# A change to a kernel

A Trainium2 kernel in raw Bass for eight cores. Each change is traced through the code before it is run; then its result is given, and at the end why.

## The inputs

From the reference program:

~~~python
kernel_name = 'mk_macaron_d1_jaxref_1024_54a90f'
def setup_inputs(seed: int = 0):
    np.random.seed(seed)
    _w = jnp.asarray
    def _L0_attn_setup():
        import jax, jax.numpy as jnp
        import numpy as np
        D_IN = 1024
        D_ATT = 1024
        D_OUT = 1024
        N, S = (8, 4096)
        key = jax.random.key(seed)
        ks = jax.random.split(key, 5)
        sc_in = 1.0 / np.sqrt(D_IN)
        sc_att = 1.0 / np.sqrt(D_ATT)
        return {'x': jax.random.normal(ks[0], (N, S, D_IN), dtype=jnp.float32), 'Wq': jax.random.normal(ks[1], (D_IN, D_ATT), dtype=jnp.float32) * sc_in, 'bq': jnp.zeros((D_ATT,), dtype=jnp.float32), 'Wk': jax.random.normal(ks[2], (D_IN, D_ATT), dtype=jnp.float32) * sc_in, 'bk': jnp.zeros((D_ATT,), dtype=jnp.float32), 'Wv': jax.random.normal(ks[3], (D_IN, D_ATT), dtype=jnp.float32) * sc_in, 'bv': jnp.zeros((D_ATT,), dtype=jnp.float32), 'Wo': jax.random.normal(ks[4], (D_ATT, D_OUT), dtype=jnp.float32) * sc_att, 'bo': jnp.zeros((D_OUT,), dtype=jnp.float32)}
    _L0_attn_in = _L0_attn_setup()
    def _L0_ffn_setup():
        import jax, jax.numpy as jnp
        import numpy as np
        D_MODEL = 1024
        key = jax.random.key(seed)
        k_x, k_w, k_a1, k_a2 = jax.random.split(key, 4)
        x = jax.random.normal(k_x, (4, 2048, D_MODEL), dtype=jnp.float32)
        weight = jax.random.normal(k_w, (D_MODEL, D_MODEL), dtype=jnp.float32) * 0.02
        aux_weight1 = jax.random.normal(k_a1, (D_MODEL, D_MODEL), dtype=jnp.float32) * 0.02
        aux_weight2 = jax.random.normal(k_a2, (D_MODEL, D_MODEL), dtype=jnp.float32) * 0.02
        bias = jnp.zeros((D_MODEL,), dtype=jnp.float32)
        return {'x': x, 'weight': weight, 'aux_weight1': aux_weight1, 'aux_weight2': aux_weight2, 'bias': bias}
    _L0_ffn_in = _L0_ffn_setup()
    _d = {
        "L0_attn_x": _L0_attn_in["x"],
        "L0_attn_Wq": _L0_attn_in["Wq"],
        "L0_attn_bq": _L0_attn_in["bq"],
        "L0_attn_Wk": _L0_attn_in["Wk"],
        "L0_attn_bk": _L0_attn_in["bk"],
        "L0_attn_Wv": _L0_attn_in["Wv"],
        "L0_attn_bv": _L0_attn_in["bv"],
        "L0_attn_Wo": _L0_attn_in["Wo"],
        "L0_attn_bo": _L0_attn_in["bo"],
        "L0_ffn_weight": _L0_ffn_in["weight"],
        "L0_ffn_aux_weight1": _L0_ffn_in["aux_weight1"],
        "L0_ffn_aux_weight2": _L0_ffn_in["aux_weight2"],
        "L0_ffn_bias": _L0_ffn_in["bias"],
    }
    _x0 = _d["L0_attn_x"]
    _d["L0_attn_x"] = jax.random.normal(jax.random.fold_in(jax.random.key(seed), 1), (32, 2048, 1024), dtype=_x0.dtype)
    del _x0
    return _d
~~~

## The kernel

This version passes the check below. Parts that the changes do not touch are left out, as marked.

~~~python
import numpy as np
import concourse.bass as bass
import concourse.mybir as mybir
from concourse.bass_utils import run_bass_kernel_spmd
F32 = mybir.dt.float32
BF16 = mybir.dt.bfloat16
AF = mybir.ActivationFunctionType
ALU = mybir.AluOpType
AX = mybir.AxisListType
NCORES = 8
SEQ_PER_CORE = 4
S_LEN = 2048
D = 1024
TILE = 512
NT = SEQ_PER_CORE * S_LEN // TILE
NB = 4 * NT
TPS = S_LEN // TILE
NCH = D // 128
NPE = 6
def build_program():
    nc = bass.Bass("TRN2", target_bir_lowering=False)
    x_d = nc.dram_tensor("x", [SEQ_PER_CORE * S_LEN, D], F32, kind="ExternalInput").ap()
    wt_d = nc.dram_tensor("Wt", [D, D], F32, kind="ExternalInput").ap()
    a1_d = nc.dram_tensor("A1", [D, D], F32, kind="ExternalInput").ap()
    a2_d = nc.dram_tensor("A2", [D, D], F32, kind="ExternalInput").ap()
    wq_d = nc.dram_tensor("Wq", [D, D], F32, kind="ExternalInput").ap()
    wk_d = nc.dram_tensor("Wk", [D, D], F32, kind="ExternalInput").ap()
    wv_d = nc.dram_tensor("Wv", [D, D], F32, kind="ExternalInput").ap()
    wo_d = nc.dram_tensor("Wo", [D, D], F32, kind="ExternalInput").ap()
    bcol_d = {n: nc.dram_tensor(n, [128, NCH], F32, kind="ExternalInput").ap() for n in ("bq", "bk", "bv")}
    brow_d = {n: nc.dram_tensor(n, [D], F32, kind="ExternalInput").ap() for n in ("bo", "bfn")}
    ibf_d = nc.dram_tensor("Ibf", [128, 128], BF16, kind="ExternalInput").ap()
    out_d = nc.dram_tensor("out", [SEQ_PER_CORE * S_LEN, D], F32, kind="ExternalOutput").ap()
    y1sp = nc.dram_tensor("y1sp", [NT, 128, 4 * D], F32, kind="Internal").ap()
    u2sp = nc.dram_tensor("u2sp", [NT, 128, 4 * D], BF16, kind="Internal").ap()
    def sb(name, cols, dt=F32):
        return nc.alloc_sbuf_tensor(name, [128, cols], dt).ap()
    Mb = sb("Mb", NCH * D, BF16)
    W1 = sb("W1", NCH * D, BF16)
    W2 = sb("W2", NCH * D, BF16)
    W3 = sb("W3", NCH * D, BF16)
    XR = [sb(f"xr{i}", 4 * D) for i in range(3)]
    BF, BO = sb("BF", D), sb("BO", D)
    Tr = [sb(f"tr{i}", D) for i in range(4)]
    U = [sb(f"u{i}", D, BF16) for i in range(4)]
    UF = [sb(f"uf{i}", D, BF16) for i in range(4)]
    U2F = [sb(f"u2f{i}", 4 * D, BF16) for i in range(2)]
    ER = [sb(f"er{i}", TILE) for i in range(4)]
    RR = [sb(f"rr{i}", TILE) for i in range(4)]
    W4 = sb("W4", NCH * D, BF16)
    ibf = sb("ibf", 128, BF16)
    bcol = {n: sb(n + "_s", NCH) for n in ("bq", "bk", "bv")}
    KsumP, KVP = sb("KsumP", NCH * NT), sb("KVP", NCH * NT)
    Ksum, KV = sb("Ksum", NCH * SEQ_PER_CORE), sb("KV", NCH * SEQ_PER_CORE)
# ... lines 55 to 58 left out
    nb = [sb(f"nb{i}", 1) for i in range(4)]
    c_mhalf, c_eps6 = sb("c_mhalf", 1), sb("c_eps6", 1)
    Ab = [W1[:, 4 * D * i: 4 * D * i + 4 * D] for i in range(2)]
    Tf = [W2.bitcast(F32)[:, D * i: D * i + D] for i in range(4)]
    PP = [nc.alloc_psum_tensor(f"pp{i}", [128, D], F32).ap() for i in range(4)]
    HB = [PP[i // 2][:, 512 * (i % 2): 512 * (i % 2) + 512] for i in range(8)]
    psT = [HB[6 + i].bitcast(BF16) for i in range(2)]
    sem = nc.alloc_semaphore
    s_ibf, s_bcol, s_bf, s_bo = sem("s_ibf"), sem("s_bcol"), sem("s_bf"), sem("s_bo")
    s_w1 = [[sem(f"s_w1_{h}_{c}") for c in range(NCH)] for h in range(3)]
    s_a2 = [sem(f"s_a2_{c}") for c in range(NCH)]
    s_wk, s_wv, s_wq, s_wo = sem("s_wk"), sem("s_wv"), sem("s_wq"), sem("s_wo")
    s_x = [sem(f"s_x{i}") for i in range(3)]
    s_y1st = [sem(f"s_y1st{i}") for i in range(3)]
    s_u2st = [sem(f"s_u2st{i}") for i in range(2)]
    s_y1ld = [sem(f"s_y1ld{i}") for i in range(3)]
    s_u2ld = [sem(f"s_u2ld{i}") for i in range(2)]
    s_out = [sem(f"s_out{i}") for i in range(3)]
    s_u1t = [sem(f"s_u1t{i}") for i in range(4)]
    s_u2t = [sem(f"s_u2t{i}") for i in range(4)]
    s_u3t = [sem(f"s_u3t{i}") for i in range(4)]
    p_pt, p_m, p_t1, p_f1, p_k, p_v = (sem(n) for n in ("p_pt", "p_m", "p_t1", "p_f1", "p_k", "p_v"))
    p_q, p_o, p_f2 = (sem(n) for n in ("p_q", "p_o", "p_f2"))
    a_nb = sem("a_nb")
    a_pt, a_m, a_t1, a_th1, a_n2, a_kr = (sem(n) for n in ("a_pt", "a_m", "a_t1", "a_th1", "a_n2", "a_kr"))
    a_q, a_ln, a_w, a_g, a_th2 = (sem(n) for n in ("a_q", "a_ln", "a_w", "a_g", "a_th2"))
    v_pt, v_m = sem("v_pt"), sem("v_m")
    v_const, v_s1, v_n1, v_b1, v_y1, v_s2, v_kv, v_sum = (
        sem(n) for n in ("v_const", "v_s1", "v_n1", "v_b1", "v_y1", "v_s2", "v_kv", "v_sum"))
    v_qf, v_V, v_bo, v_y2, v_s3, v_bf, v_out = (
        sem(n) for n in ("v_qf", "v_V", "v_bo", "v_y2", "v_s3", "v_bf", "v_out"))
    g_r1, g_r2, g_n3 = sem("g_r1"), sem("g_r2"), sem("g_n3")
    def yslot(k):
        return (k + 1) % 3
    OPAIR = [PP[3], PP[2], PP[1], PP[3]]
    def qbank(k, c):
        return HB[(0, 1, 6, 7, 2, 3, 4, 5)[c] if k == 0 else (1, 4, 6, 2, 4, 7, 1, 6)[c]]
    def fpair(k, q):
        return PP[(0, 1, 1, 0)[q] if k + 1 < NT else q]
    def U1BUF(b):
        return U[b] if b < 4 else U[b % 2]
# ... lines 100 to 103 left out
    def kbank(c):
        return PP[1 + c % 2][:, 0:512]
    def vbank(c):
        return PP[1 + c % 2][:, 512:1024]
    def sync_program(s):
# ... lines 109 to 121 left out
        load_x(1)
        s.wait_ge(s_wv, 16)
        load_x(2)
        s.dma_start(out=BO, in_=brow_d["bo"].partition_broadcast(128)).then_inc(s_bo, 16)
        for k in range(NT):
            s.wait_ge(v_y1, 4 * (k + 1))
            s.dma_start(out=y1sp[k], in_=XR[k % 3]).then_inc(s_y1st[k % 3], 16)
            for q in range(4):
                s.wait_ge(s_u2t[q], 16 * (k + 1))
            s.dma_start(out=u2sp[k], in_=U2F[k % 2]).then_inc(s_u2st[k % 2], 16)
            if k + 3 < NT:
                s.wait_ge(s_y1st[k % 3], 16 * (k // 3 + 1))
                s.wait_ge(a_n2, 4 * (k + 1))
                load_x(k + 3)
        def load_y1(k):
            s.dma_start(out=XR[yslot(k)], in_=y1sp[k]).then_inc(s_y1ld[yslot(k)], 16)
        def load_u2(k):
            s.dma_start(out=U2F[k % 2], in_=u2sp[k]).then_inc(s_u2ld[k % 2], 16)
        for i in range(3):
            s.wait_ge(s_y1st[i], 16 * ((NT + 2 - i) // 3))
        for i in range(2):
            s.wait_ge(s_u2st[i], 16 * (NT // 2))
        s.wait_ge(a_n2, NB)
        load_y1(0)
        load_y1(1)
        s.wait_ge(p_v, 8 * (NT - 1))
        load_u2(0)
        s.wait_ge(p_v, 8 * NT)
        load_u2(1)
        for k in range(NT + 1):
            if k + 2 < NT:
                s.wait_ge(p_q, 8 * (k + 1))
                load_u2(k + 2)
            if k >= 1:
                for sb_ in range(4):
                    b = 4 * (k - 1) + sb_
                    s.wait_ge(v_out, b + 1)
                    s.dma_start(out=out_d[128 * b:128 * b + 128, :],
                                in_=XR[yslot(k - 1)][:, D * sb_: D * sb_ + D]).then_inc(s_out[yslot(k - 1)], 16)
            if k + 2 < NT:
                if k >= 1:
                    s.wait_ge(s_out[yslot(k - 1)], 64 * ((k - 1) // 3 + 1))
                load_y1(k + 2)
        for i in range(3):
            s.wait_ge(s_out[yslot(i)], 64 * ((NT + 2 - i) // 3))
    def gpsimd_program(g):
        def load_chunk(dst, src, c, done, lo=0, hi=D):
            g.dma_start(out=dst[:, D * c + lo: D * c + hi], in_=src[128 * c: 128 * c + 128, lo:hi]).then_inc(done, 16)
# ... lines 170 to 237 left out
    def tensor_program(t):
# ... lines 239 to 261 left out
        for c in range(NCH):
            t.wait_ge(s_a2[c], 16)
            for m in range(4):
# ... lines 265 to 268 left out
                    ins = m_matmul(m, h, c, HB[2 * m + h])
                if c == NCH - 1:
                    ins.then_inc(p_m, 1)
        def block_matmul(pair, lhs, lcols, rhs):
            for h in range(2):
                for c in range(NCH):
                    ins = t.matmul(out=pair[:, 512 * h: 512 * h + 512], lhsT=lhs[:, lcols(c): lcols(c) + 128],
                                   rhs=rhs[:, D * c + 512 * h: D * c + 512 * h + 512],
                                   start=(c == 0), stop=(c == NCH - 1))
            return ins
        def chunk_matmul(bank, w, c, fm):
            for d in range(NCH):
                ins = t.matmul(out=bank, lhsT=w[:, D * d + 128 * c: D * d + 128 * c + 128],
                               rhs=fm[:, TILE * d: TILE * d + TILE], start=(d == 0), stop=(d == NCH - 1))
            return ins
        def ffn1(b):
            if b >= NPE + 2:
                t.wait_ge(v_b1, b - 1)
# ... lines 287 to 307 left out
        def k_chunk(k, c):
            if c == 0:
                for q in range(4):
                    t.wait_ge(s_u2t[q], 16 * (k + 1))
            n = 8 * k + c
            if n >= 2:
                t.wait_ge(a_kr, n - 1)
            else:
                t.wait_ge(v_b1, 4 + n)
            chunk_matmul(kbank(c), W1, c, U2F[k % 2]).then_inc(p_k, 1)
        def v_chunk(k, c):
            n = 8 * k + c
            if n >= 2:
                t.wait_ge(v_kv, n - 1)
            chunk_matmul(vbank(c), W2, c, U2F[k % 2]).then_inc(p_v, 1)
# ... lines 323 to 357 left out
        u1_transpose(5)
        for b in range(3, NPE):
            ffn1(b)
        t.wait_ge(s_wk, 16)
        for j in range(NB):
            k, q = j // 4, j % 4
            k_chunk(k, 2 * q)
            if j == 0:
                t.wait_ge(s_wv, 16)
            v_chunk(k, 2 * q)
            if j + 6 < NB:
                ffn1(j + 6)
            k_chunk(k, 2 * q + 1)
            v_chunk(k, 2 * q + 1)
        t.wait_ge(s_wq, 16 * NCH)
        def q_chunk(k, c):
            if c == 0:
                t.wait_ge(s_u2ld[k % 2], 16 * (k // 2 + 1))
            if k >= 1:
                if c == 0:
                    if k == 1:
                        t.wait_ge(a_q, 2)
                    else:
                        t.wait_ge(v_bf, 4 * (k - 1))
                elif c == 1:
                    t.wait_ge(v_bo, 4 * (k - 1) + 2)
                elif c in (2, 5):
                    t.wait_ge(v_bo, 4 * k)
                elif c == 3:
                    t.wait_ge(v_bo, 4 * (k - 1) + 3)
                elif c == 4:
                    t.wait_ge(a_q, 8 * k + 2)
                elif c == 6:
                    t.wait_ge(v_bf, 4 * (k - 1) + 1)
                else:
                    t.wait_ge(a_q, 8 * k + 3)
            elif c < 4:
                t.wait_ge(v_b1, NB)
            elif c == 4:
                t.wait_ge(a_kr, 8 * NT - 1)
            elif c == 5:
                t.wait_ge(v_kv, 8 * NT - 1)
            elif c == 6:
                t.wait_ge(a_kr, 8 * NT)
            else:
                t.wait_ge(v_kv, 8 * NT)
            chunk_matmul(qbank(k, c), W3, c, U2F[k % 2]).then_inc(p_q, 1)
        def o_block(k, q):
            if q == 0:
                if k == 0:
                    t.wait_ge(s_wo, 16 * NCH)
                t.wait_ge(a_q, 8 * k + (4 if k == 0 else 8))
            elif q == 1:
                t.wait_ge(a_q, 8 * k + (8 if k == 0 else 5))
                if k >= 1:
                    t.wait_ge(v_bo, 4 * (k - 1) + 2)
            elif q == 2:
                if k == 0:
                    t.wait_ge(a_q, 6)
                else:
                    t.wait_ge(v_bf, 4 * (k - 1) + 3)
            else:
                t.wait_ge(v_bo, 4 * k + 1)
            for h in range(2):
                for c in range(NCH):
                    if q == 0 and h == 0:
                        t.wait_ge(v_V, 8 * k + c + 1)
                    ins = t.matmul(out=OPAIR[q][:, 512 * h: 512 * h + 512],
                                   lhsT=Ab[k % 2][:, TILE * c + 128 * q: TILE * c + 128 * q + 128],
                                   rhs=W4[:, D * c + 512 * h: D * c + 512 * h + 512],
                                   start=(c == 0), stop=(c == NCH - 1))
            ins.then_inc(p_o, 1)
        def ffn2(k, q):
            b = 4 * k + q
            if q == 0:
                if k >= 1:
                    t.wait_ge(v_bf, 4 * k)
                if k + 1 < NT:
                    t.wait_ge(a_q, 8 * (k + 1) + 1)
            elif k + 1 == NT:
                t.wait_ge(v_bo, 4 * k + (3, 2, 4)[q - 1])
            elif q == 1:
                t.wait_ge(a_q, 8 * (k + 1) + 4)
            elif q == 2:
                t.wait_ge(v_bf, b)
            else:
                t.wait_ge(a_q, 8 * (k + 1) + 7)
            t.wait_ge(s_u3t[q], 16 * (k + 1))
            block_matmul(fpair(k, q), UF[b % 4], lambda c: 128 * c, Mb).then_inc(p_f2, 1)
        for k in range(NT):
            q_chunk(k, 0)
            q_chunk(k, 1)
            q_chunk(k, 2)
            if k >= 1:
                ffn2(k - 1, 0)
            q_chunk(k, 3)
            q_chunk(k, 4)
            q_chunk(k, 5)
            q_chunk(k, 6)
            if k >= 1:
                ffn2(k - 1, 1)
            q_chunk(k, 7)
            if k >= 1:
                ffn2(k - 1, 2)
                ffn2(k - 1, 3)
            o_block(k, 0)
            o_block(k, 1)
            o_block(k, 2)
# ... lines 466 to 468 left out
    def scalar_program(a):
# ... lines 470 to 474 left out
        def u1_turn(b):
            a.wait_ge(v_n1, b + 1)
            a.wait_ge(p_f1, b - 3)
            a.dma_start(out=UF[b % 4].rearrange("p (c t) -> p c t", t=128), in_=U1BUF(b),
                        transpose=True).then_inc(s_u1t[b % 4], 16)
# ... lines 480 to 482 left out
        def m_out(m):
            a.wait_ge(p_m, m + 1)
            a.activation(out=Mb[:, D * m: D * m + D], in_=PP[(m - 4) % 3], func=AF.Copy).then_inc(a_m, 1)
# ... lines 486 to 490 left out
        def tanh1(b):
            a.wait_ge(v_b1, b + 1)
            a.activation(out=Tr[b % 4], in_=Tr[b % 4], func=AF.Tanh).then_inc(a_th1, 1)
        def norm2(b):
            a.wait_ge(g_r2, b + 1)
            if b >= 2:
                a.wait_ge(s_u2t[(b - 2) % 4], 16 * ((b - 2) // 4 + 1))
            else:
                a.wait_ge(p_t1, b + 3)
            a.activation(out=nb[b % 4], in_=rs[2][b % 4][:, 2:3], func=AF.Copy,
                         scale=rs[2][b % 4][:, 1:2]).then_inc(a_nb, 1)
            a.wait_ge(a_nb, b + 1)
            a.activation(out=U[2 + b % 2], in_=XR[(b // 4) % 3][:, D * (b % 4): D * (b % 4) + D], func=AF.Identity,
                         bias=nb[b % 4], scale=rs[2][b % 4][:, 1:2]).then_inc(a_n2, 1)
        def u2_turn(b):
            k = b // 4
            a.wait_ge(a_n2, b + 1)
            if k >= 2 and b % 4 == 0:
                a.wait_ge(p_v, 8 * (k - 1))
                a.wait_ge(s_u2st[k % 2], 16 * (k // 2))
            fm = U2F[k % 2].rearrange("p (c t) -> p c t", t=TILE)
            a.dma_start(out=fm[:, :, 128 * (b % 4): 128 * (b % 4) + 128], in_=U[2 + b % 2],
                        transpose=True).then_inc(s_u2t[b % 4], 16)
        def k_out(k, c):
            n = 8 * k + c
            a.wait_ge(p_k, n + 1)
            if n >= 4:
                a.wait_ge(v_kv, n - 3)
            a.activation(out=ER[n % 4], in_=kbank(c), func=AF.Exp, bias=bcol["bk"][:, c:c + 1], scale=1.0)
            a.activation(out=RR[n % 4], in_=kbank(c), func=AF.Relu, bias=bcol["bk"][:, c:c + 1],
                         scale=1.0).then_inc(a_kr, 1)
        m_out(4)
        m_out(5)
# ... lines 524 to 546 left out
        u1_turn(7)
        norm2(4)
        u2_turn(4)
        a.wait_ge(s_bcol, 48)
        for j in range(NB):
            k, q = j // 4, j % 4
            k_out(k, 2 * q)
            if j + 8 < NB:
                u1_turn(j + 8)
            if j + 5 < NB:
                norm2(j + 5)
            if j + 6 < NB:
                tanh1(j + 6)
            k_out(k, 2 * q + 1)
            if j + 5 < NB:
                u2_turn(j + 5)
        a.wait_ge(v_sum, SEQ_PER_CORE)
        def q_out(k, c):
            n = 8 * k + c
            a.wait_ge(p_q, n + 1)
            if n >= 4:
                a.wait_ge(v_V, n - 3)
            else:
                a.wait_ge(v_kv, 8 * NT)
            a.activation(out=ER[n % 4], in_=qbank(k, c), func=AF.Exp, bias=bcol["bq"][:, c:c + 1], scale=1.0)
            a.activation(out=RR[n % 4], in_=qbank(k, c), func=AF.Relu, bias=bcol["bq"][:, c:c + 1],
                         scale=1.0).then_inc(a_q, 1)
        def den_ln(k, c):
            n = 8 * k + c
            i = NCH * (k // TPS) + c
            a.wait_ge(v_qf, n + 1)
            a.activation(out=RR[n % 4], in_=ER[n % 4], func=AF.Ln, bias=c_eps6,
                         scale=Ksum[:, i:i + 1]).then_inc(a_ln, 1)
        def den_inv(k, c):
            n = 8 * k + c
            a.wait_ge(a_ln, n + 1)
            a.activation(out=RR[n % 4], in_=RR[n % 4], func=AF.Exp, scale=-1.0).then_inc(a_w, 1)
        def gelu(k, q):
            b = 4 * k + q
            a.wait_ge(v_bo, b + 1)
            a.activation(out=Tr[b % 4], in_=Tr[b % 4], func=AF.Gelu_apprx_tanh).then_inc(a_g, 1)
        def tanh2(k, q):
            b = 4 * k + q
            a.wait_ge(v_bf, b + 1)
            a.activation(out=Tf[q], in_=Tf[q], func=AF.Tanh).then_inc(a_th2, 1)
        def u3_turn(b):
            a.wait_ge(g_n3, b + 1)
            a.wait_ge(p_f1, NB)
            if b >= 4:
                a.wait_ge(p_f2, b - 3)
            a.dma_start(out=UF[b % 4].rearrange("p (c t) -> p c t", t=128), in_=U[b % 4],
                        transpose=True).then_inc(s_u3t[b % 4], 16)
        for k in range(NT):
            q_out(k, 0)
            q_out(k, 1)
            den_ln(k, 0)
# ... lines 603 to 628 left out
            den_inv(k, 7)
            if k >= 1:
                tanh2(k - 1, 0)
            gelu(k, 0)
            if k >= 1:
                tanh2(k - 1, 1)
                tanh2(k - 1, 2)
                tanh2(k - 1, 3)
            gelu(k, 1)
            gelu(k, 2)
            u3_turn(4 * k + 0)
            gelu(k, 3)
        for q in range(1, 4):
            u3_turn(4 * (NT - 1) + q)
        for q in range(4):
            tanh2(NT - 1, q)
    def vector_program(v):
        v.memset(c_mhalf, -0.5)
        v.memset(c_eps6, 1e-6).then_inc(v_const, 1)
        for h in range(2):
            for m in range(1, NCH, 2):
                v.wait_ge(p_pt, 8 * h + m + 1)
                v.tensor_copy(out=W4[:, D * m + 512 * h: D * m + 512 * h + 512], in_=HB[m]).then_inc(v_pt, 1)
        def moments(rows, w, m):
            v.bn_stats(out=w[:, 0:6], in_=rows[:, 0:512])
# ... lines 654 to 658 left out
        def yrows(b):
            return XR[yslot(b // 4)][:, D * (b % 4): D * (b % 4) + D]
        def stats1(b):
            if b % 4 == 0:
                v.wait_ge(s_x[(b // 4) % 3], 16 * (b // 12 + 1))
            v.wait_ge(v_s1, b)
            moments(xrows(b), bst[0], mv[1][b % 4])
            v.drain()
            v.tensor_scalar(out=rs[1][b % 4][:, 0:1], in0=mv[1][b % 4][:, 1:2], scalar1=1e-5, scalar2=None,
                            op0=ALU.add).then_inc(v_s1, 1)
        def norm1(b):
            v.wait_ge(g_r1, b + 1)
            if b >= NPE + 2:
                v.wait_ge(s_u1t[(b - 2) % 4], turned1(b - 2))
            elif b >= 6:
                v.wait_ge(p_t1, b - 1)
            elif b >= 4:
                v.wait_ge(p_t1, b - 3)
            v.tensor_scalar(out=U1BUF(b), in0=xrows(b), scalar1=mv[1][b % 4][:, 0:1], scalar2=rs[1][b % 4][:, 1:2],
                            op0=ALU.subtract, op1=ALU.mult).then_inc(v_n1, 1)
        def bias1(b):
            v.wait_ge(p_f1, b + 1)
            v.tensor_tensor(out=Tr[b % 4], in0=F1PAIR(b), in1=BF, op=ALU.add).then_inc(v_b1, 1)
        def resid1(b):
            v.wait_ge(a_th1, b + 1)
            v.scalar_tensor_tensor(out=xrows(b), in0=Tr[b % 4], scalar=0.5, in1=xrows(b),
                                   op0=ALU.mult, op1=ALU.add).then_inc(v_y1, 1)
        def stats2(b):
            if b >= 4:
                v.wait_ge(a_n2, b - 3)
            v.wait_ge(v_y1, b + 1)
            v.wait_ge(v_s2, b)
            moments(xrows(b), bst[1], mv[2][b % 4])
            v.drain()
            v.tensor_scalar(out=rs[2][b % 4][:, 2:3], in0=mv[2][b % 4][:, 0:1], scalar1=-1.0, scalar2=None, op0=ALU.mult)
            v.tensor_scalar(out=rs[2][b % 4][:, 0:1], in0=mv[2][b % 4][:, 1:2], scalar1=1e-5, scalar2=None,
                            op0=ALU.add).then_inc(v_s2, 1)
        def k_feature(k, c):
            n = 8 * k + c
            v.wait_ge(a_kr, n + 1)
            v.scalar_tensor_tensor(out=ER[n % 4], in0=ER[n % 4], scalar=1.0, in1=RR[n % 4],
                                   op0=ALU.min, op1=ALU.add, accum_out=KsumP[:, n:n + 1])
            v.drain()
        def kv_product(k, c):
            n = 8 * k + c
            v.wait_ge(p_v, n + 1)
            v.scalar_tensor_tensor(out=RR[n % 4], in0=vbank(c), scalar=1.0, in1=ER[n % 4],
                                   op0=ALU.mult, op1=ALU.mult, accum_out=KVP[:, n:n + 1]).then_inc(v_kv, 1)
        def sequence_sums(i):
            w = NCH * TPS
            Ks, KVs = Ksum[:, NCH * i: NCH * i + NCH], KV[:, NCH * i: NCH * i + NCH]
# ... lines 710 to 755 left out
        norm1(7)
        stats2(5)
        stats1(8)
        for j in range(NB):
            k, q = j // 4, j % 4
            if j + 8 < NB:
                norm1(j + 8)
            k_feature(k, 2 * q)
            kv_product(k, 2 * q)
            if j + 6 < NB:
                bias1(j + 6)
            if j + 9 < NB:
                stats1(j + 9)
            if j + 6 < NB:
                resid1(j + 6)
            k_feature(k, 2 * q + 1)
            kv_product(k, 2 * q + 1)
            if j + 6 < NB:
                stats2(j + 6)
            if j % 16 == 15:
                sequence_sums(j // 16)
        v.wait_ge(v_sum, SEQ_PER_CORE)
        v.wait_ge(s_bo, 16)
        def q_feature(k, c):
            n = 8 * k + c
            v.wait_ge(a_q, n + 1)
            v.scalar_tensor_tensor(out=ER[n % 4], in0=ER[n % 4], scalar=1.0, in1=RR[n % 4],
                                   op0=ALU.min, op1=ALU.add).then_inc(v_qf, 1)
        def attend(k, c):
            n = 8 * k + c
            i = NCH * (k // TPS) + c
            v.wait_ge(a_w, n + 1)
            if k >= 2 and c == 0:
                v.wait_ge(p_o, 4 * (k - 1))
            v.scalar_tensor_tensor(out=Ab[k % 2][:, TILE * c: TILE * c + TILE], in0=ER[n % 4], scalar=KV[:, i:i + 1],
                                   in1=RR[n % 4], op0=ALU.mult, op1=ALU.mult).then_inc(v_V, 1)
        def bias_o(k, q):
            b = 4 * k + q
            v.wait_ge(p_o, b + 1)
            v.tensor_tensor(out=Tr[b % 4], in0=OPAIR[q], in1=BO, op=ALU.add).then_inc(v_bo, 1)
        def resid2(k, q):
            b = 4 * k + q
            if q == 0:
                v.wait_ge(s_y1ld[yslot(k)], 16 * (k // 3 + 1))
            v.wait_ge(a_g, b + 1)
            v.tensor_tensor(out=yrows(b), in0=yrows(b), in1=Tr[b % 4], op=ALU.add).then_inc(v_y2, 1)
        def stats3(b):
            if b >= 4:
                v.wait_ge(g_n3, b - 3)
            v.wait_ge(v_y2, b + 1)
            v.wait_ge(v_s3, b)
            moments(yrows(b), bst[b % 2], mv[2][b % 4]).then_inc(v_s3, 1)
        def bias_f(k, q):
            b = 4 * k + q
            v.wait_ge(p_f2, b + 1)
            if k >= 1:
                v.wait_ge(v_out, b - 3)
            v.tensor_tensor(out=Tf[q], in0=fpair(k, q), in1=BF, op=ALU.add).then_inc(v_bf, 1)
        def resid3(b):
            v.wait_ge(a_th2, b + 1)
            v.wait_ge(g_n3, b + 1)
            v.scalar_tensor_tensor(out=yrows(b), in0=Tf[b % 4], scalar=0.5, in1=yrows(b),
                                   op0=ALU.mult, op1=ALU.add).then_inc(v_out, 1)
        for k in range(NT):
            q_feature(k, 0)
            if k >= 1:
                stats3(4 * (k - 1) + 2)
# ... lines 823 to 850 left out
            if k >= 1:
                bias_f(k - 1, 2)
                bias_f(k - 1, 3)
            bias_o(k, 0)
            if k >= 1:
                resid3(4 * (k - 1) + 0)
            resid2(k, 0)
# ... lines 858 to 861 left out
            resid2(k, 1)
            resid2(k, 2)
            stats3(4 * k + 1)
        stats3(NB - 2)
        resid2(NT - 1, 3)
        stats3(NB - 1)
        resid3(NB - 7)
        resid3(NB - 6)
        resid3(NB - 5)
        for q in range(4):
            bias_f(NT - 1, q)
            if q >= 1:
                resid3(NB - 5 + q)
        resid3(NB - 1)
    with nc.Block() as block:
        block.sync(sync_program)
        block.gpsimd(gpsimd_program)
# ... lines 879 to 882 left out
def kernel(L0_attn_x, L0_attn_Wq, L0_attn_bq, L0_attn_Wk, L0_attn_bk,
# ... lines 884 to 891 left out
    W = np.asarray(L0_ffn_weight, np.float32)
# ... lines 893 to 917 left out
~~~

## The check

Each version is built for the chip and then run in the instruction-level simulator with its race detector on. The run must end, and the outputs must be finite and agree with the reference within bounds. A version can fail by a data race, a semaphore race, a deadlock, NaN or inf, wrong values, a read of memory that it has not written, or a refusal by the build. The simulator fills memory that was never written with NaN and refuses most reads of bytes that still belong to an earlier tile.

## Change 1, to the kernel above

~~~diff
--- before.py
+++ after.py
@@ -17,6 +17,7 @@
 TPS = S_LEN // TILE
 NCH = D // 128
 NPE = 6
+KLATE = 8 * NT - 8
 def build_program():
     nc = bass.Bass("TRN2", target_bir_lowering=False)
     x_d = nc.dram_tensor("x", [SEQ_PER_CORE * S_LEN, D], F32, kind="ExternalInput").ap()
@@ -59,6 +60,7 @@
     nb = [sb(f"nb{i}", 1) for i in range(4)]
     c_mhalf, c_eps6 = sb("c_mhalf", 1), sb("c_eps6", 1)
     Ab = [W1[:, 4 * D * i: 4 * D * i + 4 * D] for i in range(2)]
+    Q0F = [Tr[i].bitcast(BF16) for i in range(2)]
     Tf = [W2.bitcast(F32)[:, D * i: D * i + D] for i in range(4)]
     PP = [nc.alloc_psum_tensor(f"pp{i}", [128, D], F32).ap() for i in range(4)]
     HB = [PP[i // 2][:, 512 * (i % 2): 512 * (i % 2) + 512] for i in range(8)]
@@ -72,27 +74,34 @@
     s_y1st = [sem(f"s_y1st{i}") for i in range(3)]
     s_u2st = [sem(f"s_u2st{i}") for i in range(2)]
     s_y1ld = [sem(f"s_y1ld{i}") for i in range(3)]
+    s_q0f = sem("s_q0f")
     s_u2ld = [sem(f"s_u2ld{i}") for i in range(2)]
     s_out = [sem(f"s_out{i}") for i in range(3)]
     s_u1t = [sem(f"s_u1t{i}") for i in range(4)]
     s_u2t = [sem(f"s_u2t{i}") for i in range(4)]
     s_u3t = [sem(f"s_u3t{i}") for i in range(4)]
     p_pt, p_m, p_t1, p_f1, p_k, p_v = (sem(n) for n in ("p_pt", "p_m", "p_t1", "p_f1", "p_k", "p_v"))
-    p_q, p_o, p_f2 = (sem(n) for n in ("p_q", "p_o", "p_f2"))
+    p_q, p_o, p_f2, p_last = (sem(n) for n in ("p_q", "p_o", "p_f2", "p_last"))
     a_nb = sem("a_nb")
     a_pt, a_m, a_t1, a_th1, a_n2, a_kr = (sem(n) for n in ("a_pt", "a_m", "a_t1", "a_th1", "a_n2", "a_kr"))
     a_q, a_ln, a_w, a_g, a_th2 = (sem(n) for n in ("a_q", "a_ln", "a_w", "a_g", "a_th2"))
     v_pt, v_m = sem("v_pt"), sem("v_m")
     v_const, v_s1, v_n1, v_b1, v_y1, v_s2, v_kv, v_sum = (
         sem(n) for n in ("v_const", "v_s1", "v_n1", "v_b1", "v_y1", "v_s2", "v_kv", "v_sum"))
-    v_qf, v_V, v_bo, v_y2, v_s3, v_bf, v_out = (
-        sem(n) for n in ("v_qf", "v_V", "v_bo", "v_y2", "v_s3", "v_bf", "v_out"))
+    v_qf, v_V, v_bo, v_y2, v_s3, v_bf, v_out, v_last = (
+        sem(n) for n in ("v_qf", "v_V", "v_bo", "v_y2", "v_s3", "v_bf", "v_out", "v_last"))
     g_r1, g_r2, g_n3 = sem("g_r1"), sem("g_r2"), sem("g_n3")
     def yslot(k):
         return (k + 1) % 3
     OPAIR = [PP[3], PP[2], PP[1], PP[3]]
     def qbank(k, c):
-        return HB[(0, 1, 6, 7, 2, 3, 4, 5)[c] if k == 0 else (1, 4, 6, 2, 4, 7, 1, 6)[c]]
+        return HB[(0, 1, 6, 7)[c % 4] if k == 0 else (1, 4, 6, 2, 4, 7, 1, 6)[c]]
+    def attended(k):
+        return U2F[0] if k == 0 else Ab[k % 2]
+    def kslot(n):
+        return n % 4 if n < KLATE else n % 2
+    def qslot(n):
+        return 2 + n % 2 if n < NCH else n % 4
     def fpair(k, q):
         return PP[(0, 1, 1, 0)[q] if k + 1 < NT else q]
     def U1BUF(b):
@@ -126,6 +135,10 @@
         for k in range(NT):
             s.wait_ge(v_y1, 4 * (k + 1))
             s.dma_start(out=y1sp[k], in_=XR[k % 3]).then_inc(s_y1st[k % 3], 16)
+            if k == NT - 1:
+                s.wait_ge(s_u2st[0], 16)
+                for i in range(2):
+                    s.dma_start(out=Q0F[i], in_=u2sp[0][:, 2 * D * i: 2 * D * i + 2 * D]).then_inc(s_q0f, 16)
             for q in range(4):
                 s.wait_ge(s_u2t[q], 16 * (k + 1))
             s.dma_start(out=u2sp[k], in_=U2F[k % 2]).then_inc(s_u2st[k % 2], 16)
@@ -144,26 +157,34 @@
         s.wait_ge(a_n2, NB)
         load_y1(0)
         load_y1(1)
-        s.wait_ge(p_v, 8 * (NT - 1))
-        load_u2(0)
         s.wait_ge(p_v, 8 * NT)
         load_u2(1)
         for k in range(NT + 1):
             if k + 2 < NT:
-                s.wait_ge(p_q, 8 * (k + 1))
+                if k == 0:
+                    s.wait_ge(p_o, 4)
+                else:
+                    s.wait_ge(p_q, 8 * (k + 1))
                 load_u2(k + 2)
             if k >= 1:
                 for sb_ in range(4):
                     b = 4 * (k - 1) + sb_
-                    s.wait_ge(v_out, b + 1)
-                    s.dma_start(out=out_d[128 * b:128 * b + 128, :],
-                                in_=XR[yslot(k - 1)][:, D * sb_: D * sb_ + D]).then_inc(s_out[yslot(k - 1)], 16)
+                    if b < NB - 1:
+                        s.wait_ge(v_out, b + 1)
+                        s.dma_start(out=out_d[128 * b:128 * b + 128, :],
+                                    in_=XR[yslot(k - 1)][:, D * sb_: D * sb_ + D]).then_inc(s_out[yslot(k - 1)], 16)
+                    else:
+                        for h in range(2):
+                            s.wait_ge(v_last, h + 1)
+                            s.dma_start(out=out_d[128 * b:128 * b + 128, 512 * h: 512 * h + 512],
+                                        in_=XR[yslot(k - 1)][:, D * sb_ + 512 * h: D * sb_ + 512 * h + 512],
+                                        ).then_inc(s_out[yslot(k - 1)], 16)
             if k + 2 < NT:
                 if k >= 1:
                     s.wait_ge(s_out[yslot(k - 1)], 64 * ((k - 1) // 3 + 1))
                 load_y1(k + 2)
         for i in range(3):
-            s.wait_ge(s_out[yslot(i)], 64 * ((NT + 2 - i) // 3))
+            s.wait_ge(s_out[yslot(i)], 64 * ((NT + 2 - i) // 3) + (16 if yslot(i) == yslot(NT - 1) else 0))
     def gpsimd_program(g):
         def load_chunk(dst, src, c, done, lo=0, hi=D):
             g.dma_start(out=dst[:, D * c + lo: D * c + hi], in_=src[128 * c: 128 * c + 128, lo:hi]).then_inc(done, 16)
@@ -269,13 +290,6 @@
                     ins = m_matmul(m, h, c, HB[2 * m + h])
                 if c == NCH - 1:
                     ins.then_inc(p_m, 1)
-        def block_matmul(pair, lhs, lcols, rhs):
-            for h in range(2):
-                for c in range(NCH):
-                    ins = t.matmul(out=pair[:, 512 * h: 512 * h + 512], lhsT=lhs[:, lcols(c): lcols(c) + 128],
-                                   rhs=rhs[:, D * c + 512 * h: D * c + 512 * h + 512],
-                                   start=(c == 0), stop=(c == NCH - 1))
-            return ins
         def chunk_matmul(bank, w, c, fm):
             for d in range(NCH):
                 ins = t.matmul(out=bank, lhsT=w[:, D * d + 128 * c: D * d + 128 * c + 128],
@@ -358,25 +372,16 @@
         u1_transpose(5)
         for b in range(3, NPE):
             ffn1(b)
-        t.wait_ge(s_wk, 16)
-        for j in range(NB):
-            k, q = j // 4, j % 4
-            k_chunk(k, 2 * q)
-            if j == 0:
-                t.wait_ge(s_wv, 16)
-            v_chunk(k, 2 * q)
-            if j + 6 < NB:
-                ffn1(j + 6)
-            k_chunk(k, 2 * q + 1)
-            v_chunk(k, 2 * q + 1)
-        t.wait_ge(s_wq, 16 * NCH)
         def q_chunk(k, c):
             if c == 0:
-                t.wait_ge(s_u2ld[k % 2], 16 * (k // 2 + 1))
+                if k == 0:
+                    t.wait_ge(s_q0f, 32)
+                else:
+                    t.wait_ge(s_u2ld[k % 2], 16 * ((k + 1) // 2))
             if k >= 1:
                 if c == 0:
                     if k == 1:
-                        t.wait_ge(a_q, 2)
+                        t.wait_ge(a_q, 6)
                     else:
                         t.wait_ge(v_bf, 4 * (k - 1))
                 elif c == 1:
@@ -393,28 +398,30 @@
                     t.wait_ge(a_q, 8 * k + 3)
             elif c < 4:
                 t.wait_ge(v_b1, NB)
-            elif c == 4:
-                t.wait_ge(a_kr, 8 * NT - 1)
-            elif c == 5:
-                t.wait_ge(v_kv, 8 * NT - 1)
-            elif c == 6:
-                t.wait_ge(a_kr, 8 * NT)
             else:
-                t.wait_ge(v_kv, 8 * NT)
-            chunk_matmul(qbank(k, c), W3, c, U2F[k % 2]).then_inc(p_q, 1)
+                t.wait_ge(a_q, c - 3)
+            if k == 0:
+                for d in range(NCH):
+                    ins = t.matmul(out=qbank(k, c), lhsT=W3[:, D * d + 128 * c: D * d + 128 * c + 128],
+                                   rhs=Q0F[d // 4][:, TILE * (d % 4): TILE * (d % 4) + TILE],
+                                   start=(d == 0), stop=(d == NCH - 1))
+                ins.then_inc(p_q, 1)
+            else:
+                chunk_matmul(qbank(k, c), W3, c, U2F[k % 2]).then_inc(p_q, 1)
         def o_block(k, q):
             if q == 0:
                 if k == 0:
                     t.wait_ge(s_wo, 16 * NCH)
-                t.wait_ge(a_q, 8 * k + (4 if k == 0 else 8))
+                t.wait_ge(a_q, 8 * k + 8)
             elif q == 1:
-                t.wait_ge(a_q, 8 * k + (8 if k == 0 else 5))
-                if k >= 1:
+                if k == 0:
+                    t.wait_ge(a_kr, 8 * NT)
+                    t.wait_ge(v_kv, 8 * NT)
+                else:
+                    t.wait_ge(a_q, 8 * k + 5)
                     t.wait_ge(v_bo, 4 * (k - 1) + 2)
             elif q == 2:
-                if k == 0:
-                    t.wait_ge(a_q, 6)
-                else:
+                if k >= 1:
                     t.wait_ge(v_bf, 4 * (k - 1) + 3)
             else:
                 t.wait_ge(v_bo, 4 * k + 1)
@@ -423,7 +430,7 @@
                     if q == 0 and h == 0:
                         t.wait_ge(v_V, 8 * k + c + 1)
                     ins = t.matmul(out=OPAIR[q][:, 512 * h: 512 * h + 512],
-                                   lhsT=Ab[k % 2][:, TILE * c + 128 * q: TILE * c + 128 * q + 128],
+                                   lhsT=attended(k)[:, TILE * c + 128 * q: TILE * c + 128 * q + 128],
                                    rhs=W4[:, D * c + 512 * h: D * c + 512 * h + 512],
                                    start=(c == 0), stop=(c == NCH - 1))
             ins.then_inc(p_o, 1)
@@ -443,23 +450,51 @@
             else:
                 t.wait_ge(a_q, 8 * (k + 1) + 7)
             t.wait_ge(s_u3t[q], 16 * (k + 1))
-            block_matmul(fpair(k, q), UF[b % 4], lambda c: 128 * c, Mb).then_inc(p_f2, 1)
-        for k in range(NT):
+            for h in range(2):
+                for c in range(NCH):
+                    ins = t.matmul(out=fpair(k, q)[:, 512 * h: 512 * h + 512], lhsT=UF[b % 4][:, 128 * c: 128 * c + 128],
+                                   rhs=Mb[:, D * c + 512 * h: D * c + 512 * h + 512],
+                                   start=(c == 0), stop=(c == NCH - 1))
+                if b == NB - 1:
+                    ins.then_inc(p_last, 1)
+            if b < NB - 1:
+                ins.then_inc(p_f2, 1)
+        t.wait_ge(s_wk, 16)
+        for j in range(NB - 4):
+            k, q = j // 4, j % 4
+            k_chunk(k, 2 * q)
+            if j == 0:
+                t.wait_ge(s_wv, 16)
+            v_chunk(k, 2 * q)
+            if j + 6 < NB:
+                ffn1(j + 6)
+            k_chunk(k, 2 * q + 1)
+            v_chunk(k, 2 * q + 1)
+        t.wait_ge(s_wq, 16 * NCH)
+        q_chunk(0, 0)
+        for q in range(4):
+            k_chunk(NT - 1, 2 * q)
+            v_chunk(NT - 1, 2 * q)
+            q_chunk(0, 2 * q + 1)
+            k_chunk(NT - 1, 2 * q + 1)
+            v_chunk(NT - 1, 2 * q + 1)
+            if q < 3:
+                q_chunk(0, 2 * q + 2)
+        for q in range(4):
+            o_block(0, q)
+        for k in range(1, NT):
             q_chunk(k, 0)
             q_chunk(k, 1)
             q_chunk(k, 2)
-            if k >= 1:
-                ffn2(k - 1, 0)
+            ffn2(k - 1, 0)
             q_chunk(k, 3)
             q_chunk(k, 4)
             q_chunk(k, 5)
             q_chunk(k, 6)
-            if k >= 1:
-                ffn2(k - 1, 1)
+            ffn2(k - 1, 1)
             q_chunk(k, 7)
-            if k >= 1:
-                ffn2(k - 1, 2)
-                ffn2(k - 1, 3)
+            ffn2(k - 1, 2)
+            ffn2(k - 1, 3)
             o_block(k, 0)
             o_block(k, 1)
             o_block(k, 2)
@@ -514,10 +549,12 @@
         def k_out(k, c):
             n = 8 * k + c
             a.wait_ge(p_k, n + 1)
-            if n >= 4:
+            if n >= KLATE:
+                a.wait_ge(v_kv, n - 1)
+            elif n >= 4:
                 a.wait_ge(v_kv, n - 3)
-            a.activation(out=ER[n % 4], in_=kbank(c), func=AF.Exp, bias=bcol["bk"][:, c:c + 1], scale=1.0)
-            a.activation(out=RR[n % 4], in_=kbank(c), func=AF.Relu, bias=bcol["bk"][:, c:c + 1],
+            a.activation(out=ER[kslot(n)], in_=kbank(c), func=AF.Exp, bias=bcol["bk"][:, c:c + 1], scale=1.0)
+            a.activation(out=RR[kslot(n)], in_=kbank(c), func=AF.Relu, bias=bcol["bk"][:, c:c + 1],
                          scale=1.0).then_inc(a_kr, 1)
         m_out(4)
         m_out(5)
@@ -547,40 +584,30 @@
         u1_turn(7)
         norm2(4)
         u2_turn(4)
-        a.wait_ge(s_bcol, 48)
-        for j in range(NB):
-            k, q = j // 4, j % 4
-            k_out(k, 2 * q)
-            if j + 8 < NB:
-                u1_turn(j + 8)
-            if j + 5 < NB:
-                norm2(j + 5)
-            if j + 6 < NB:
-                tanh1(j + 6)
-            k_out(k, 2 * q + 1)
-            if j + 5 < NB:
-                u2_turn(j + 5)
-        a.wait_ge(v_sum, SEQ_PER_CORE)
         def q_out(k, c):
             n = 8 * k + c
             a.wait_ge(p_q, n + 1)
-            if n >= 4:
-                a.wait_ge(v_V, n - 3)
+            if k == 0:
+                if c < 2:
+                    a.wait_ge(v_kv, KLATE)
+                else:
+                    a.wait_ge(v_V, c - 1)
             else:
                 a.wait_ge(v_kv, 8 * NT)
-            a.activation(out=ER[n % 4], in_=qbank(k, c), func=AF.Exp, bias=bcol["bq"][:, c:c + 1], scale=1.0)
-            a.activation(out=RR[n % 4], in_=qbank(k, c), func=AF.Relu, bias=bcol["bq"][:, c:c + 1],
+                a.wait_ge(v_V, n - 3)
+            a.activation(out=ER[qslot(n)], in_=qbank(k, c), func=AF.Exp, bias=bcol["bq"][:, c:c + 1], scale=1.0)
+            a.activation(out=RR[qslot(n)], in_=qbank(k, c), func=AF.Relu, bias=bcol["bq"][:, c:c + 1],
                          scale=1.0).then_inc(a_q, 1)
         def den_ln(k, c):
             n = 8 * k + c
             i = NCH * (k // TPS) + c
             a.wait_ge(v_qf, n + 1)
-            a.activation(out=RR[n % 4], in_=ER[n % 4], func=AF.Ln, bias=c_eps6,
+            a.activation(out=RR[qslot(n)], in_=ER[qslot(n)], func=AF.Ln, bias=c_eps6,
                          scale=Ksum[:, i:i + 1]).then_inc(a_ln, 1)
         def den_inv(k, c):
             n = 8 * k + c
             a.wait_ge(a_ln, n + 1)
-            a.activation(out=RR[n % 4], in_=RR[n % 4], func=AF.Exp, scale=-1.0).then_inc(a_w, 1)
+            a.activation(out=RR[qslot(n)], in_=RR[qslot(n)], func=AF.Exp, scale=-1.0).then_inc(a_w, 1)
         def gelu(k, q):
             b = 4 * k + q
             a.wait_ge(v_bo, b + 1)
@@ -596,7 +623,46 @@
                 a.wait_ge(p_f2, b - 3)
             a.dma_start(out=UF[b % 4].rearrange("p (c t) -> p c t", t=128), in_=U[b % 4],
                         transpose=True).then_inc(s_u3t[b % 4], 16)
-        for k in range(NT):
+        a.wait_ge(s_bcol, 48)
+        for j in range(NB - 4):
+            k, q = j // 4, j % 4
+            k_out(k, 2 * q)
+            if j + 8 < NB:
+                u1_turn(j + 8)
+            if j + 5 < NB:
+                norm2(j + 5)
+            if j + 6 < NB:
+                tanh1(j + 6)
+            k_out(k, 2 * q + 1)
+            if j + 5 < NB:
+                u2_turn(j + 5)
+        a.wait_ge(v_sum, 1)
+        q_out(0, 0)
+        k_out(NT - 1, 0)
+        den_ln(0, 0)
+        q_out(0, 1)
+        k_out(NT - 1, 1)
+        den_inv(0, 0)
+        den_ln(0, 1)
+        q_out(0, 2)
+        for q in range(1, 4):
+            k_out(NT - 1, 2 * q)
+            den_inv(0, 2 * q - 1)
+            den_ln(0, 2 * q)
+            q_out(0, 2 * q + 1)
+            k_out(NT - 1, 2 * q + 1)
+            den_inv(0, 2 * q)
+            den_ln(0, 2 * q + 1)
+            if q < 3:
+                q_out(0, 2 * q + 2)
+        den_inv(0, 7)
+        a.wait_ge(v_sum, SEQ_PER_CORE)
+        gelu(0, 0)
+        gelu(0, 1)
+        gelu(0, 2)
+        u3_turn(0)
+        gelu(0, 3)
+        for k in range(1, NT):
             q_out(k, 0)
             q_out(k, 1)
             den_ln(k, 0)
@@ -629,19 +695,33 @@
             den_inv(k, 7)
             if k >= 1:
                 tanh2(k - 1, 0)
-            gelu(k, 0)
-            if k >= 1:
+            if k + 1 < NT:
+                gelu(k, 0)
                 tanh2(k - 1, 1)
                 tanh2(k - 1, 2)
                 tanh2(k - 1, 3)
-            gelu(k, 1)
-            gelu(k, 2)
-            u3_turn(4 * k + 0)
-            gelu(k, 3)
-        for q in range(1, 4):
-            u3_turn(4 * (NT - 1) + q)
-        for q in range(4):
+                gelu(k, 1)
+                gelu(k, 2)
+                u3_turn(4 * k)
+                gelu(k, 3)
+            else:
+                tanh2(k - 1, 1)
+                tanh2(k - 1, 2)
+                gelu(k, 0)
+                tanh2(k - 1, 3)
+                gelu(k, 1)
+                u3_turn(4 * k)
+                gelu(k, 2)
+                u3_turn(4 * k + 1)
+                gelu(k, 3)
+        u3_turn(NB - 2)
+        u3_turn(NB - 1)
+        for q in range(3):
             tanh2(NT - 1, q)
+        for h in range(2):
+            a.wait_ge(v_bf, NB + h)
+            a.activation(out=Tf[3][:, 512 * h: 512 * h + 512], in_=Tf[3][:, 512 * h: 512 * h + 512],
+                         func=AF.Tanh).then_inc(a_th2, 1)
     def vector_program(v):
         v.memset(c_mhalf, -0.5)
         v.memset(c_eps6, 1e-6).then_inc(v_const, 1)
@@ -696,13 +776,13 @@
         def k_feature(k, c):
             n = 8 * k + c
             v.wait_ge(a_kr, n + 1)
-            v.scalar_tensor_tensor(out=ER[n % 4], in0=ER[n % 4], scalar=1.0, in1=RR[n % 4],
+            v.scalar_tensor_tensor(out=ER[kslot(n)], in0=ER[kslot(n)], scalar=1.0, in1=RR[kslot(n)],
                                    op0=ALU.min, op1=ALU.add, accum_out=KsumP[:, n:n + 1])
             v.drain()
         def kv_product(k, c):
             n = 8 * k + c
             v.wait_ge(p_v, n + 1)
-            v.scalar_tensor_tensor(out=RR[n % 4], in0=vbank(c), scalar=1.0, in1=ER[n % 4],
+            v.scalar_tensor_tensor(out=RR[kslot(n)], in0=vbank(c), scalar=1.0, in1=ER[kslot(n)],
                                    op0=ALU.mult, op1=ALU.mult, accum_out=KVP[:, n:n + 1]).then_inc(v_kv, 1)
         def sequence_sums(i):
             w = NCH * TPS
@@ -756,39 +836,25 @@
         norm1(7)
         stats2(5)
         stats1(8)
-        for j in range(NB):
-            k, q = j // 4, j % 4
-            if j + 8 < NB:
-                norm1(j + 8)
-            k_feature(k, 2 * q)
-            kv_product(k, 2 * q)
-            if j + 6 < NB:
-                bias1(j + 6)
-            if j + 9 < NB:
-                stats1(j + 9)
-            if j + 6 < NB:
-                resid1(j + 6)
-            k_feature(k, 2 * q + 1)
-            kv_product(k, 2 * q + 1)
-            if j + 6 < NB:
-                stats2(j + 6)
-            if j % 16 == 15:
-                sequence_sums(j // 16)
-        v.wait_ge(v_sum, SEQ_PER_CORE)
-        v.wait_ge(s_bo, 16)
         def q_feature(k, c):
             n = 8 * k + c
             v.wait_ge(a_q, n + 1)
-            v.scalar_tensor_tensor(out=ER[n % 4], in0=ER[n % 4], scalar=1.0, in1=RR[n % 4],
+            v.scalar_tensor_tensor(out=ER[qslot(n)], in0=ER[qslot(n)], scalar=1.0, in1=RR[qslot(n)],
                                    op0=ALU.min, op1=ALU.add).then_inc(v_qf, 1)
         def attend(k, c):
             n = 8 * k + c
             i = NCH * (k // TPS) + c
             v.wait_ge(a_w, n + 1)
-            if k >= 2 and c == 0:
-                v.wait_ge(p_o, 4 * (k - 1))
-            v.scalar_tensor_tensor(out=Ab[k % 2][:, TILE * c: TILE * c + TILE], in0=ER[n % 4], scalar=KV[:, i:i + 1],
-                                   in1=RR[n % 4], op0=ALU.mult, op1=ALU.mult).then_inc(v_V, 1)
+            if c == 0:
+                if k == 0:
+                    v.wait_ge(p_v, 8 * (NT - 1))
+                    v.wait_ge(s_u2st[0], 16 * (NT // 2))
+                elif k == 1:
+                    v.wait_ge(p_k, 8 * NT)
+                else:
+                    v.wait_ge(p_o, 4 * (k - 1))
+            v.scalar_tensor_tensor(out=attended(k)[:, TILE * c: TILE * c + TILE], in0=ER[qslot(n)], scalar=KV[:, i:i + 1],
+                                   in1=RR[qslot(n)], op0=ALU.mult, op1=ALU.mult).then_inc(v_V, 1)
         def bias_o(k, q):
             b = 4 * k + q
             v.wait_ge(p_o, b + 1)
@@ -816,7 +882,57 @@
             v.wait_ge(g_n3, b + 1)
             v.scalar_tensor_tensor(out=yrows(b), in0=Tf[b % 4], scalar=0.5, in1=yrows(b),
                                    op0=ALU.mult, op1=ALU.add).then_inc(v_out, 1)
-        for k in range(NT):
+        for j in range(NB - 4):
+            k, q = j // 4, j % 4
+            if j + 8 < NB:
+                norm1(j + 8)
+            k_feature(k, 2 * q)
+            kv_product(k, 2 * q)
+            if j + 6 < NB:
+                bias1(j + 6)
+            if j + 9 < NB:
+                stats1(j + 9)
+            if j + 6 < NB:
+                resid1(j + 6)
+            k_feature(k, 2 * q + 1)
+            kv_product(k, 2 * q + 1)
+            if j + 6 < NB:
+                stats2(j + 6)
+            if j % 16 == 15:
+                sequence_sums(j // 16)
+        v.wait_ge(v_sum, 1)
+        q_feature(0, 0)
+        k_feature(NT - 1, 0)
+        kv_product(NT - 1, 0)
+        q_feature(0, 1)
+        k_feature(NT - 1, 1)
+        kv_product(NT - 1, 1)
+        attend(0, 0)
+        q_feature(0, 2)
+        for q in range(1, 4):
+            k_feature(NT - 1, 2 * q)
+            kv_product(NT - 1, 2 * q)
+            attend(0, 2 * q - 1)
+            q_feature(0, 2 * q + 1)
+            k_feature(NT - 1, 2 * q + 1)
+            kv_product(NT - 1, 2 * q + 1)
+            attend(0, 2 * q)
+            if q < 3:
+                q_feature(0, 2 * q + 2)
+        attend(0, 7)
+        sequence_sums(SEQ_PER_CORE - 1)
+        v.wait_ge(v_sum, SEQ_PER_CORE)
+        v.wait_ge(s_bo, 16)
+        bias_o(0, 0)
+        resid2(0, 0)
+        stats3(0)
+        bias_o(0, 1)
+        bias_o(0, 2)
+        bias_o(0, 3)
+        resid2(0, 1)
+        resid2(0, 2)
+        stats3(1)
+        for k in range(1, NT):
             q_feature(k, 0)
             if k >= 1:
                 stats3(4 * (k - 1) + 2)
@@ -851,6 +967,8 @@
             if k >= 1:
                 bias_f(k - 1, 2)
                 bias_f(k - 1, 3)
+            if k + 1 == NT:
+                break
             bias_o(k, 0)
             if k >= 1:
                 resid3(4 * (k - 1) + 0)
@@ -862,17 +980,41 @@
             resid2(k, 1)
             resid2(k, 2)
             stats3(4 * k + 1)
+        last = NT - 1
+        bias_o(last, 0)
+        resid3(NB - 8)
+        resid2(last, 0)
+        stats3(NB - 4)
+        bias_o(last, 1)
+        resid2(last, 1)
+        stats3(NB - 3)
+        bias_o(last, 2)
+        bias_o(last, 3)
+        resid2(last, 2)
         stats3(NB - 2)
-        resid2(NT - 1, 3)
+        resid2(last, 3)
         stats3(NB - 1)
+        bias_f(last, 0)
         resid3(NB - 7)
         resid3(NB - 6)
+        bias_f(last, 1)
         resid3(NB - 5)
-        for q in range(4):
-            bias_f(NT - 1, q)
-            if q >= 1:
-                resid3(NB - 5 + q)
-        resid3(NB - 1)
+        resid3(NB - 4)
+        bias_f(last, 2)
+        resid3(NB - 3)
+        for h in range(2):
+            v.wait_ge(p_last, h + 1)
+            if h == 0:
+                v.wait_ge(v_out, NB - 4)
+            v.tensor_tensor(out=Tf[3][:, 512 * h: 512 * h + 512], in0=fpair(last, 3)[:, 512 * h: 512 * h + 512],
+                            in1=BF[:, 512 * h: 512 * h + 512], op=ALU.add).then_inc(v_bf, 1)
+            if h == 0:
+                resid3(NB - 2)
+        for h in range(2):
+            v.wait_ge(a_th2, NB + h)
+            y = yrows(NB - 1)[:, 512 * h: 512 * h + 512]
+            v.scalar_tensor_tensor(out=y, in0=Tf[3][:, 512 * h: 512 * h + 512], scalar=0.5, in1=y,
+                                   op0=ALU.mult, op1=ALU.add).then_inc(v_last, 1)
     with nc.Block() as block:
         block.sync(sync_program)
         block.gpsimd(gpsimd_program)
~~~

### Trace

1. The diff in order.
- `KLATE = 8 * NT - 8` = 120 (NT = 16, NB = 64).
- `Q0F` is a bf16 view of Tr[0] and Tr[1].
- New semaphores are `s_q0f`, `p_last` and `v_last`. `qbank(0, c)` becomes HB 0, 1, 6, 7 by `c % 4`. New helpers are `attended`, `kslot` and `qslot`.
- Sync: two loads of u2sp[0] into Q0F; `load_u2(0)` removed; load_u2(2) waits `p_o` 4; block 63 is stored in halves; the final `s_out` count changes.
- PE: `block_matmul` removed (inlined in `ffn2`); q_chunk(0) waits changed and interleaved with the K/V of tile 15; `o_block` waits changed; `ffn2` signals `p_last` for b = 63.
- ACT: slots, waits, interleave, and a reordered tail with split tanh.
- DVE: the same interleave, new `attend` waits, the loop broken at k = 15, and a new tail.

2. Q0F bytes. Tr[i] has 1024 fp32 columns, so 2048 bf16 columns, equal to `2 * D`. The slice `Q0F[d // 4][:, TILE * (d % 4): ...]` ends at 2048 for d = 3 and d = 7. U2F stores feature chunk c at `TILE * c`, so u2sp[0] columns 0 to 2047 are chunks 0 to 3. The mapping is right.

3. Is Tr free when the load starts? Sync has passed `s.wait_ge(v_y1, 4 * (k + 1))` with k = 15, so v_y1 = 64 and resid1(63) has read Tr[3], with all earlier resid1 done. The u2sp[0] store is covered by `s.wait_ge(s_u2st[0], 16)`. Later stores on that semaphore are chained: u2_turn(8) waits s_u2st[0] 16 before store 2 can follow. So the 16 can only come from store 0. Both loads add 16 and PE waits for the full 32, as the Trainium skill's DMA page requires (only the full count means landed). The next writer of Tr[0] is bias_o(0,0), behind p_o 1, which follows all q_chunk(0) matmuls on in-order PE.

4. Shortened loops. With j up to 59: ffn1, bias1, tanh1 and resid1 need j ≤ 57 for block 63; u2_turn(63) is at j = 58; norm1 and u1_turn end at j = 55. Nothing is lost. sequence_sums(0..2) run at j = 15, 31, 47, and (3) is called afterwards. Its body is partly left out. In the former code, j = 63 also had no stats2 between the last kv_product and the sums, so the new neighbours are no closer.

5. Slots of ER and RR.
- k_out(120) writes slot 0 after v_kv 119; the former user 116 needs only 117. k_out(121), slot 1, waits 120, and 117 needs 118. k_out(122), slot 0, waits 121, which is kv_product(120) done. k_out(127) waits 126, so 125 is done.
- q_out(0,0) and (0,1) write slots 2 and 3 after v_kv 120, so 118 and 119 are finished. q_out(0,2) waits v_V 1, which is attend(0,0), slot 2.
- q_out(1,0), n = 8, slot 0, waits v_kv 128. n = 10, slot 2, waits v_V 7, so attend(0,6) is done. n = 11 waits v_V 8.

No slot is overwritten early.

6. PSUM in the interleave. K and V use HB 2, 4 and 3, 5; q_chunk(0) uses 0, 1, 6, 7. c < 4 waits `v_b1` 64, so every F1 pair has been read. c = 4 waits a_q 1, the reader of HB0 at c = 0; c = 7 waits a_q 4. These are banks apart from K/V, so concurrent reads do not collide. o_block(0,0) on PP3 waits a_q 8; q = 1 on PP2 waits a_kr 128 and v_kv 128, which also frees PP1 for q = 2; q = 3 waits v_bo 1. For q_chunk(1): c = 0 on HB1 waits a_q 6 (q_out(0,5)); c = 1 on HB4 waits v_bo 2; c = 2 and 5 wait v_bo 4; c = 3 waits v_bo 3. ffn2(0,0) on PP0 waits a_q 9.

7. Does the interleave deadlock?
- Head: PE q0, k120 (a_kr 119), v120 (v_kv 119), q1, k121 (a_kr 120), v121 (v_kv 120), q2. ACT: q_out0, k_out120, den_ln0 (v_qf 1 from DVE's first item), q_out1, k_out121, den_inv0, den_ln1 (v_qf 2). DVE reaches qf1 after kv120, which needs p_v 121 and a_kr 121, both issued earlier. q_out2 needs v_V 1: kf121, kv121 (p_v 122) and at0 (a_w 1) all precede it.
- Middle: k_out122 needs p_k 123, and PE needs only a_kr 121. den_ln2 needs v_qf 3, which DVE gives right after at0. q_out3 needs v_V 2: kf122, kv122, then at1 with a_w 2 from den_inv1. k_out123 needs v_kv 122. q_out4 needs p_q 5 (PE: a_q 1) and v_V 3.
- End: k_out126, den_inv5, den_ln6, q_out7 (v_V 6), k_out127, den_inv6, den_ln7, den_inv7; DVE then does at6, at7 and sequence_sums(3).

Each wait points to earlier work. ACT's `v_sum` 4 comes only after den_inv7, so at7 is not blocked.

8. U2F[0] as the attended tile. attend(0,0) waits `p_v` 120 and `s_u2st[0]` 128, so tile 14 has been consumed by K and V and its eighth even store has landed. The next writer is load_u2(2), behind p_o 4, after the last o_block(0) read. The counts follow: q_chunk(1) waits s_u2ld[1] 16, (2) waits s_u2ld[0] 16, (3) waits 32, (15) waits 128 on [1], whose loads are 1, 3, ..., 15, eight of them. load_u2(1) still has p_v 128. Ab[1] is half of W1: attend(1,0) waits p_k 128. Ab[0] is first written at k = 2 behind p_o 4, after all K matmuls.

9. Early Ksum and KV. den_ln(0,c) and attend(0,c) read columns 0 to 7 of sequence 0; both engines wait v_sum 1. sequence_sums(3) writes columns 24 to 31 by its printed slices.

10. DVE and ACT tail. The break at k = 15 follows bias_f(14,3). bias_o(15,0), resid3(56) (a_th2 57), resid2(15,0) (a_g 61): ACT runs tanh2(14,1) and (14,2), whose v_bf 58 and 59 exist, then gelu(15,0). u3_turn(60) precedes gelu(15,2) and needs g_n3 61; stats3(60) is before bias_o(15,1). u3_turn(61) needs stats3(61), issued before bias_o(15,2). resid2(15,3) then finds a_g 64. ffn2(15,0..3) wait v_bf 60, v_bo 63, 62, 64, all produced before bias_f(15,0). norm3 is left out; its printed signal is `g_n3`.

11. Block 63 in halves. v_bf goes 61, 62, 63, then 64 and 65; ACT waits 64 and 65. a_th2 reaches 63 after three tanh2, then 64 and 65, as DVE waits. DVE reads HB6 after p_last 1 while PE writes HB7: separate banks. Tf[3] is reused after v_out 60, resid3(59). Is norm3(63)'s read of y ordered before the final write, which no longer waits g_n3? ffn2(15,3) waits s_u3t[3] 256, from u3_turn(63), which waits g_n3 64; p_last carries that order. p_f2 ends at 63 and v_out at 63; the largest printed waits are p_f2 63 and v_out 63.

12. Output counts. yslot(15) = 1 = yslot(0): six tiles give 384, plus one extra half DMA, 400, matching the added 16. The middle `s_out` waits concern earlier tiles only.

13. The lines of gpsimd_program that load Wq into W3 and Wo into W4 are left out. PE now needs s_wq before tile 15's K/V, so a hidden wait on late p_v would matter; no printed line shows one.

14. Forecast: the version should pass. The riskiest new access is attend(0,·) writing U2F[0], closed by `v.wait_ge(s_u2st[0], 16 * (NT // 2))` with `p_v` 120. The remaining risk lies in the unseen weight loads.

Verdict before the run: it passes the check (chance of passing: 84 in 100).

### Result

The version passed the check. It also gave the right result on a Trainium2 chip.

## Why change 1 passed

A near version deadlocked:

~~~text
DeadlockException: Deadlock detected!
simulate(): machine quiescent with 5 timeline(s) still parked — deadlock:
  Core 0: ACT waits for PE, PE waits for ACT.
  Core 0: ACT is stuck at I-10112 (EventSemaphore, just before kernel.py:556): p_k (Sem173) is 118 and must be >= 121. PE I-5120 (Matmult, kernel.py:295) would add 1, but comes 8 instructions after I-5112, where PE is stuck; 7 more instructions would add to it.
  Core 0: PE is stuck at I-5112 (EventSemaphore, just before kernel.py:295): a_kr (Sem185) is 118 and must be >= 119. ACT I-10115 (Activation, kernel.py:557) would add 1, but comes 3 instructions after I-10112, where ACT is stuck; 7 more instructions would add to it.
[cut]
~~~

From that version to this one:

~~~diff
--- before.py
+++ after.py
@@ -18,5 +18,5 @@
 NCH = D // 128
 NPE = 6
-KLATE = 8 * NT - 10
+KLATE = 8 * NT - 8
 def build_program():
     nc = bass.Bass("TRN2", target_bir_lowering=False)
@@ -461,5 +461,5 @@
                 ins.then_inc(p_f2, 1)
         t.wait_ge(s_wk, 16)
-        for j in range(NB - 5):
+        for j in range(NB - 4):
             k, q = j // 4, j % 4
             k_chunk(k, 2 * q)
@@ -625,5 +625,5 @@
                         transpose=True).then_inc(s_u3t[b % 4], 16)
         a.wait_ge(s_bcol, 48)
-        for j in range(NB - 5):
+        for j in range(NB - 4):
             k, q = j // 4, j % 4
             k_out(k, 2 * q)
@@ -883,5 +883,5 @@
             v.scalar_tensor_tensor(out=yrows(b), in0=Tf[b % 4], scalar=0.5, in1=yrows(b),
                                    op0=ALU.mult, op1=ALU.add).then_inc(v_out, 1)
-        for j in range(NB - 5):
+        for j in range(NB - 4):
             k, q = j // 4, j % 4
             if j + 8 < NB:
~~~

The easiest place to break was the join between the shortened K/V loops and the hand-written interleave. The first K/V chunk of that tail is `k_chunk(NT - 1, 0)`, which is chunk n = 120. The line `for j in range(NB - 4):` on PE, ACT and DVE runs j = 0 to 59 at two chunks a trip, so n = 0 to 119. The counts therefore meet without a gap.

In the near version the same three loops say `range(NB - 5)`. They end at j = 58 and n = 117, so chunks 118 and 119 of tile 14 are issued by no engine.

The message matches. `p_k` and `a_kr` both stand at 118. PE's first late chunk, n = 120, waits `t.wait_ge(a_kr, n - 1)`, that is 119. ACT's `k_out(NT - 1, 0)` waits `a.wait_ge(p_k, n + 1)`, that is 121. PE I-5120 and "7 more instructions" are the tail's eight `p_k` increments. All of them come after the wait where PE is stuck, and that wait needs the `a_kr` increment of the skipped chunk 118.

The rule comes from the code: waits are absolute counts, so the loop trips plus the tail must cover every n. After the join, every wait in the interleave points to earlier work, and tile 0's slots 2 and 3 are freed by `a.wait_ge(v_kv, KLATE)`, with KLATE = 120.

The trace in hindsight. Step 7 decided it: its head names a_kr 119, the wait on which PE stuck in the near version, and it walks the waits of all three engines. Step 4 said of the shortened loops "Nothing is lost", counting the ffn1, u2_turn and norm1 ends. It did not write out that j = 59 issues chunks 118 and 119, which is the join the near version broke.

Step 10 rested on left-out norm3 and step 13 on the left-out weight loads in gpsimd_program. The passing run settles step 13's doubt: no hidden wait there stops PE's earlier `s_wq` wait. The chip result is reported separately as right.

To carry over. When the last trips of a loop are peeled into a hand-written interleave on several engines, check that the loop's last index plus one is the first index of the tail, because absolute semaphore counts turn a skipped chunk into a deadlock.
